# A change to a kernel

A Trainium2 kernel in Tile for eight cores. Each change is traced through the code before it is run; then its result is given, and at the end why.

## The inputs

From the reference program:

~~~python
kernel_name = 'mk_adj_resnorm_d2_adj_512_d5411a'
~~~

The reference program's inputs, by name, type and shape, before any split over the cores:

~~~text
x: bfloat16 [4096, 512]
adj: bfloat16 [4096, 4096]
L0_gnn_Wq: bfloat16 [512, 512]
L0_gnn_bq: bfloat16 [512]
L0_gnn_Wk: bfloat16 [512, 512]
L0_gnn_bk: bfloat16 [512]
L0_gnn_Wv: bfloat16 [512, 512]
L0_gnn_bv: bfloat16 [512]
L1_gnn_W1: bfloat16 [512, 128]
L1_gnn_b1: bfloat16 [128]
L1_gnn_W2: bfloat16 [128, 512]
L1_gnn_b2: bfloat16 [512]
~~~

## The kernel

This version passes the check below.

~~~python
from concourse import mybir
import concourse.bass as bass
from concourse.masks import make_identity
from concourse.dve_ops import TENSOR_ADD_SAT
from concourse.libnrt import PhysicalAddress, get_dma_mask_from_physical, logical_to_physical_core_id
BF = mybir.dt.bfloat16
F32 = mybir.dt.float32
I32 = mybir.dt.int32
ALU = mybir.AluOpType
AF = mybir.ActivationFunctionType
ENG = mybir.EngineType
CORES = ("core_a", "core_b", "hbm")
GROUPS = [list(range(8))]
EPS = 1e-5
HALF_SCALE = 0.5 / 512 ** 0.5
LAG = 10
NM = 32 - LAG
WARM = 6
NS = 30
CLAMP = 35.0
SUM_LO, SUM_HI = 1e-20, 1e30
PARTIES = [(0, (1, 2)), (0, (4, 5, 6)), (0, (3, 7)),
           (1, (0, 1, 2)), (1, (4, 5, 6)), (1, (3, 7)),
           (2, (0, 1, 2, 3, 4, 5, 6)), (2, (7,)),
           (3, (0, 1, 2, 3, 4, 5, 6)), (3, (7,))]
def party(v, rank):
    return [u == v and rank in ranks for u, ranks in PARTIES].index(True)
def input_shard_spec():
    return {"adj": (CORES, None), "L0_gnn_Wk": (None, CORES)}
def kernel(tc, ins, outs):
    nc = tc.nc
    x, adj = ins["x"], ins["adj"]
    out = outs[0]
    with tc.sbuf_pool(name="keep", bufs=1) as keep, tc.psum_pool(name="ps", bufs=8) as ps:
        def bank(shape, dt, name):
            return ps.tile(shape, dt, name=name, tag="bank")
        stage_cm = tc.sbuf_pool(name="stage", bufs=1)
        stage = stage_cm.__enter__()
        wq = keep.tile([128, 4, 512], BF, name="wq", tag="a")
        wk = stage.tile([128, 4, 64], BF, name="wk")
        xo = stage.tile([128, 4, 512], BF, name="xo")
        xs = stage.tile([128, 512], BF, name="xs")
        xq = stage.tile([128, 3, 4, 128], BF, name="xq")
        bq = stage.tile([128, 4], BF, name="bq")
        nc.scalar.dma_start(out=bq[:], in_=ins["L0_gnn_bq"][:].rearrange("(p k) -> p k", k=4))
        pid = nc.scalar.partition_id()
        def x_tiles(p):
            half = nc.s_assert_within(p >> 2, 0, 1)
            quarter = nc.s_assert_within(p & 3, 0, 3)
            v = x[:, :].rearrange("(s q p u) d -> q u p s d", s=4, q=2, u=4)
            return v[bass.ds(half, 1), bass.ds(quarter, 1)].rearrange("q u p s d -> p (q u s) d")
        nc.scalar.dma_start(out=xs[:], in_=x_tiles(pid)[:, 0, :])
        nc.scalar.dma_start(out=xo[:], in_=x[bass.ds(pid * 512, 512), :].rearrange("(p v) d -> p v d", v=4))
        eps = keep.tile([128, 1], F32, name="eps")
        nc.vector.memset(eps[:], EPS)
        e0 = stage.tile([128, 1], F32, name="e0")
        nc.scalar.activation(e0[:], eps[:], AF.Exp)
        nc.sync.dma_start(out=wk[:], in_=ins["L0_gnn_Wk"][:, :].rearrange("(p k) d -> p k d", k=4))
        for k in (0, 2):
            nc.sync.dma_start(out=wq[:, k:k + 2, :], in_=ins["L0_gnn_Wq"][:, :].rearrange("(p k) d -> p k d", k=4)[:, k:k + 2, :])
        ident = keep.tile([128, 128], BF, name="ident")
        make_identity(nc, ident[:])
        ones = keep.tile([128, 128], BF, name="ones")
        nc.vector.memset(ones[:], 1.0)
        warm = stage.tile([128, 512], BF, name="warm", tag="bv_r")
        nc.vector.memset(warm[:], 0.0)
        warm_ps = bank([128, 512], F32, "warm_ps")
        for _ in range(WARM):
            nc.tensor.matmul(warm_ps[:], lhsT=warm[:, 0:128], rhs=warm[:], start=True, stop=True)
        XT = keep.tile([128, 32, 512], BF, name="XT", tag="xt")
        xn = keep.tile([128, 32, 512], BF, name="xn")
        adjT = keep.tile([128, 32, 512], BF, name="adjT")
        PT = keep.tile([128, 32, 512], BF, name="PT")
        acc = keep.tile([128, 2, 512], F32, name="acc")
        nc.gpsimd.memset(acc[:], 0.0)
        qT = keep.tile([128, 4, 512], BF, name="qT")
        xoT = stage.tile([128, 4, 512], BF, name="xoT", tag="c")
        wvt = keep.tile([128, 4, 512], BF, name="wvt")
        w1 = keep.tile([128, 4, 128], BF, name="w1")
        w2 = keep.tile([128, 512], BF, name="w2")
        b1b = keep.tile([128, 128], BF, name="b1b")
        b2b = keep.tile([128, 512], BF, name="b2b")
        xb = keep.tile([128, 4, 512], F32, name="xb")
        sums = keep.tile([128, 4], F32, name="sums")
        rcp = keep.tile([128, 4], F32, name="rcp")
        ob = [keep.tile([128, 4, 128], BF, name=f"ob{v}") for v in range(4)]
        def load_quads(name, src, c0, as_=None):
            if as_ is None:
                as_ = stage.tile([128, 16, 128], BF, name=name, tag="as", bufs=3)
            for a in range(4):
                c1 = c0 + 128 * a
                nc.sync.dma_start(out=as_[32 * a:32 * a + 32],
                                  in_=src[:, c1:c1 + 128].rearrange("(b c) f -> c b f", c=32))
            return as_
        def load_adj(r, as_=None):
            return load_quads(f"as{r}", adj, 512 * r, as_)
        def xcols(t, d):
            return xn[:, t, :].rearrange("p (q u) -> p u q", u=4)[:, d, :]
        def load_xn(r, lo=0, hi=4):
            nc.sync.dma_start(out=xn[:, 4 * r + lo:4 * r + hi, :],
                              in_=x[512 * r:512 * r + 512, :].rearrange("(p v) d -> p v d", v=4)[:, lo:hi, :])
        def spread(dst, u, as_):
            nc.vector.transpose(out=dst.rearrange("p (b c) -> p b c", c=32),
                                in_=as_[:].rearrange("p b (q u) -> p b u q", u=4)[:, :, u, :])
        sends = {}
        def transpose_tile(s, tp=None):
            xm = stage.tile([128, 512], BF, name=f"xm{s}", tag="xm", bufs=2)
            if s == 0:
                for m in range(4):
                    nc.tensor.transpose(tp[:, m, :], xs[:].rearrange("p (q m) -> p m q", m=4)[:, m, :], ident[:])
                nc.scalar.copy(xm[:], tp[:].rearrange("p m q -> p (m q)"))
            else:
                nc.vector.transpose(out=xm[:].rearrange("p (u b c) -> p u b c", u=4, c=32),
                                    in_=xq[:, s - 1].rearrange("p b (q u) -> p u b q", u=4))
            sends[s] = xm
        def send_tile(cc, s):
            inc = cc.remote_dma_broadcast_einops(XT[:, 8 * s:8 * s + 8, :], sends[s][:], remote_sem=cc.sems[s],
                                                 repeat="R p f -> S p R f")
            cc.wait_inc(cc.sems[s], inc, acquire=[XT[:, 8 * s:8 * s + 8, :]])
        def scores(t, name, sp=None, ms=range(4)):
            if sp is None:
                sp = bank([128, 512], F32, name)
            for m in ms:
                nc.tensor.matmul(sp[:], lhsT=XT[:, t, 128 * m:128 * m + 128], rhs=qT[:, m, :], start=(m == 0), stop=(m == 3))
            return sp
        def row_sums(tag):
            sm = bank([128, 4], F32, f"sum_ps{tag}")
            srcs = [acb[:, h, :] for h in range(2)] + [PT[:, t, :] for t in range(NS, 32)]
            for v in range(4):
                for k, a in enumerate(srcs):
                    nc.tensor.matmul(sm[:, v:v + 1], lhsT=a.rearrange("p (q v) -> p v q", v=4)[:, v, :], rhs=ones[:, 0:1],
                                     start=(k == 0), stop=(k == len(srcs) - 1))
            return sm
        ORDER = {ENG.PE, ENG.DVE, ENG.Activation, ENG.SP}
        ms = stage.tile([128, 8, 256], BF, name="ms", tag="b")
        mu = stage.tile([64, 8, 16], BF, name="mu")
        with tc.collective(replica_groups=GROUPS, sems=6, shared_outs=[XT[:], ms[:], mu[:]]) as cc, tc.manual_schedule(engines=ORDER):
            pid_sp = nc.sync.partition_id()
            table = stage.tile([64, 16], BF, name="table")
            nc.vector.reduce_max(table[:], ident[0:64, 0:64].rearrange("p (j u) -> p j u", u=4), axis=mybir.AxisListType.X)
            pick = stage.tile([64, 4], BF, name="pick")
            nc.vector.reduce_max(pick[:], ident[0:64, 0:64].rearrange("p (j u) -> p u j", u=4), axis=mybir.AxisListType.X)
            mine = stage.tile([128, 64, 4], BF, name="mine")
            mine_u = stage.tile([64, 16], BF, name="mine_u")
            mp = [bank([128, 64], F32, f"mp{d}") for d in range(4)]
            for k in range(4):
                for d in range(4):
                    nc.tensor.matmul(mp[d][:], lhsT=wq[:, k, 128 * d:128 * d + 128], rhs=wk[:, k, :],
                                     start=(k == 0), stop=(k == 3))
            up = bank([64, 1], F32, "up")
            for k in range(4):
                nc.tensor.matmul(up[:], lhsT=wk[:, k, :], rhs=bq[:, k:k + 1], start=(k == 0), stop=(k == 3))
            def evac(on_act, dst, src):
                if on_act:
                    nc.scalar.copy(dst, src)
                else:
                    nc.vector.tensor_copy(dst, src)
            for d in range(4):
                evac(d % 2, mine[:, :, d], mp[d][:])
            uc = stage.tile([64, 1], F32, name="uc")
            nc.vector.tensor_copy(uc[:], up[:])
            nc.vector.tensor_scalar(out=mine_u[:], in0=table[:], scalar1=uc[:], scalar2=0.0, op0=ALU.mult, op1=ALU.add)
            inc = cc.remote_dma_broadcast_einops(ms[:], mine[:].rearrange("p i d -> p (i d)"), remote_sem=cc.sems[4], repeat="R p f -> S p R f")
            cc.wait_inc(cc.sems[4], inc, acquire=[ms[:]])
            inc = cc.remote_dma_broadcast_einops(mu[:], mine_u[:], remote_sem=cc.sems[5], repeat="R p f -> S p R f")
            cc.wait_inc(cc.sems[5], inc, acquire=[mu[:]])
            transpose_tile(0, bank([128, 4, 128], BF, "xt_ps0"))
            send_tile(cc, 0)
            as0 = stage.tile([128, 16, 128], BF, name="as0", tag="as", bufs=3)
            nc.gpsimd.tensor_copy(as0[:, 0, 0:1], sends[0][:, 0:1])
            staged = {0: load_adj(0, as0)}
            xt = x_tiles(pid_sp)
            def load_xq(s):
                for a in range(4):
                    nc.sync.dma_start(out=xq[32 * a:32 * a + 32, s - 1],
                                      in_=xt[:, s, 128 * a:128 * a + 128].rearrange("(b c) f -> c b f", c=32))
            load_xq(1)
            load_xn(0, 0, 2)
            staged[1] = load_adj(1)
            load_xn(0, 2, 4)
            u_sb = keep.tile([128, 4], F32, name="u_sb")
            nc.tensor.matmul(warm_ps[:], lhsT=warm[:, 0:128], rhs=warm[:], start=True, stop=True)
            for d in range(4):
                tp = bank([128, 4, 128], BF, f"xot_ps{d}")
                for v in range(4):
                    nc.tensor.transpose(tp[:, v, :], xo[:, v, 128 * d:128 * d + 128], ident[:])
                evac(d % 2 == 0, xoT[:, d, :].rearrange("p (q v) -> p v q", v=4), tp[:])
            qps = [bank([128, 512], F32, f"qp{m}") for m in range(4)]
            def qmm(m, d):
                nc.tensor.matmul(qps[m][:], lhsT=ms[:].rearrange("p r (j m d) -> p m d (r j)", m=4, d=4)[:, m, d], rhs=xoT[:, d, :],
                                 start=(d == 0), stop=(d == 3))
            for d in range(2):
                for m in range(4):
                    qmm(m, d)
            u_ps = bank([128, 4], F32, "u_ps")
            nc.tensor.matmul(u_ps[:], lhsT=mu[:].rearrange("p r j -> p (r j)"), rhs=pick[:], start=True, stop=True)
            nc.vector.tensor_scalar(out=u_sb[:], in0=u_ps[:], scalar1=HALF_SCALE, scalar2=0.0, op0=ALU.mult, op1=ALU.add)
            for m in range(4):
                qmm(m, 2)
                qmm(m, 3)
                if m % 2:
                    nc.scalar.activation(qT[:, m, :], qps[m][:], AF.Identity, bias=u_sb[:, m:m + 1], scale=HALF_SCALE)
                else:
                    nc.vector.tensor_scalar(out=qT[:, m, :], in0=qps[m][:], scalar1=HALF_SCALE, scalar2=u_sb[:, m:m + 1],
                                            op0=ALU.mult, op1=ALU.add)
            OT = None
            done = 0
            for t in range(32):
                r, u = divmod(t, 4)
                if t == 0:
                    spread(adjT[:, 0, :], 0, staged[0])
                    spread(adjT[:, 1, :], 1, staged[0])
                    bvb = stage.tile([128, 512], BF, name="bvb", tag="bv_r")
                if u == 0:
                    if r:
                        load_xn(r)
                    if r in (1, 3):
                        load_xq(2 + r // 2)
                    if r + 2 < 8:
                        staged[r + 2] = load_adj(r + 2)
                    if r == 3:
                        nc.sync.dma_start(out=bvb[:], in_=ins["L0_gnn_bv"][:].partition_broadcast(128))
                        nc.sync.dma_start(out=b2b[:], in_=ins["L1_gnn_b2"][:].partition_broadcast(128))
                        nc.sync.dma_start(out=b1b[:], in_=ins["L1_gnn_b1"][:].partition_broadcast(128))
                    if r == 6:
                        wv = load_quads("wv", ins["L0_gnn_Wv"], 0)
                    if r == 4:
                        nc.sync.dma_start(out=w1[:], in_=ins["L1_gnn_W1"][:, :].rearrange("(k p) d -> p k d", p=128))
                        nc.sync.dma_start(out=w2[:], in_=ins["L1_gnn_W2"][:, :])
                if t == 0:
                    first = [scores(e, f"s{e}", None, range(3)) for e in range(2)]
                    for e in range(2):
                        scores(e, None, first[e], (3,))
                sp = first[t] if t < 2 else scores(t, f"s{t}")
                if u % 2 == 0:
                    T = stage.tile([128, 2, 512], F32, name=f"T{t}", tag="T", bufs=2)
                nc.vector.custom_op(TENSOR_ADD_SAT, out=T[:, u % 2, :], in0=sp[:], in1=adjT[:, t, :], s0=CLAMP, s1=-3e38)
                if t in (1, 9, 17):
                    transpose_tile(1 + t // 8)
                    send_tile(cc, 1 + t // 8)
                for t2 in () if t == 0 else (2, 3) if t == 1 else (t + 2,) if t < 30 else ():
                    spread(adjT[:, t2, :], t2 % 4, staged[t2 // 4])
                if t in (27, 28, 30, 31):
                    u2 = (27, 28, 30, 31).index(t)
                    spread(wvt[:, u2, :], u2, wv)
                if t >= 30:
                    nc.scalar.activation(PT[:, t, :], T[:, u % 2, :], AF.Exp, scale=2.0)
                elif u % 2:
                    nc.scalar.activation(PT[:, t - 1:t + 1, :], T[:], AF.Exp, scale=2.0)
                    if t == NS - 1:
                        acb = stage.tile([128, 2, 512], BF, name="acb", tag="b")
                    if t < NS:
                        nc.gpsimd.tensor_tensor(out=acb[:] if t == NS - 1 else acc[:], in0=acc[:],
                                                in1=PT[:, t - 1:t + 1, :], op=ALU.add)
                if t == 18:
                    for v in range(4):
                        nc.gpsimd.tensor_tensor(out=xb[:, v, :], in0=xo[:, v, :], in1=bvb[:], op=ALU.add)
                if OT is None and t >= 5:
                    OT = [bank([128, 512], F32, f"OT{d}") for d in range(4)]
                if t >= 5:
                    target = min(NM, (2, 2, 4)[t - 5] if t < 8 else 4 + (t - 7) * (NM - 4) // 22)
                    while done < target:
                        for d in range(4):
                            nc.tensor.matmul(OT[d][:], lhsT=xcols(done, d), rhs=PT[:, done, :],
                                             start=(done == 0), stop=(done == NM - 1))
                        done += 1
                if done == NM and t == 29:
                    ots = keep.tile([128, 4, 512], F32, name="ots", tag="a")
                    for d in range(4):
                        if d % 2:
                            nc.vector.tensor_copy(ots[:, d, :], OT[d][:])
                        else:
                            nc.scalar.copy(ots[:, d, :], OT[d][:])
            assert done == NM, done
        def lag_bank(v):
            return bank([128, 4, 128], F32, f"lag{v}")
        def late_av(lp, v, d_range=range(4), t_range=range(NM, 32)):
            for d in d_range:
                for t in t_range:
                    nc.tensor.matmul(lp[:, d, :], lhsT=xcols(t, d),
                                     rhs=PT[:, t, :].rearrange("p (q v) -> p v q", v=4)[:, v, :],
                                     start=(t == NM), stop=(t == 31))
        def join(v, lp):
            nc.vector.tensor_tensor(out=ob[v][:], in0=lp[:], in1=ots[:].rearrange("p d (q v) -> p d v q", v=4)[:, :, v, :],
                                    op=ALU.add)
        with tc.manual_schedule(engines={ENG.PE}):
            lps = [lag_bank(v) for v in range(4)]
            for ts in (range(NM, 30), range(30, 32)):
                for v in range(4):
                    late_av(lps[v], v, (0,), ts)
            sm = row_sums("a")
            nc.vector.tensor_copy(sums[:], sm[:])
            ok = keep.tile([128, 4], BF, name="ok")
            ok2 = keep.tile([128, 4], BF, name="ok2")
            nc.vector.tensor_scalar(out=ok[:], in0=sums[:], scalar1=SUM_LO, scalar2=1.0, op0=ALU.is_ge, op1=ALU.mult)
            nc.vector.scalar_tensor_tensor(out=ok2[:], in0=sums[:], scalar=SUM_HI, in1=ok[:], op0=ALU.is_le, op1=ALU.mult)
            late_av(lps[0], 0, (1, 2, 3))
            join(0, lps[0])
            okp = bank([1, 1], F32, "ok_ps")
            for v in range(4):
                nc.tensor.matmul(okp[:], lhsT=ok2[:, v:v + 1], rhs=ones[:, 0:1], start=(v == 0), stop=(v == 3))
            flag = keep.tile([1, 1], I32, name="flag")
            nc.vector.tensor_scalar(out=flag[:], in0=okp[:], scalar1=511.5, scalar2=1.0, op0=ALU.is_lt, op1=ALU.mult)
            late_av(lps[1], 1, (1, 2, 3))
        bad = nc.values_load(flag[0:1, 0:1], engines=[ENG.PE, ENG.DVE, ENG.Activation, ENG.Pool, ENG.SP], min_val=0, max_val=1)
        with tc.If(bad > 0):
            rm = stage.tile([128, 2, 512], F32, name="rm", tag="T", bufs=2)
            R, mB = rm[:, 0, :], rm[:, 1, :]
            tmp2 = stage.tile([128, 2, 512], F32, name="tmp", tag="T", bufs=2)
            tmp, identf, mk = tmp2[:, 0, :], tmp2[:, 1, 0:128], tmp2[:, 1, 128:129]
            dg = stage.tile([128, 128], BF, name="dg", tag="bv_r")
            def at(tile, t):
                return tile[:, bass.ds(t, 1), :].rearrange("p o q -> p (o q)")
            def shifted(t, name):
                sp = bank([128, 512], F32, name)
                for m in range(4):
                    nc.tensor.matmul(sp[:], lhsT=at(XT, t)[:, 128 * m:128 * m + 128], rhs=qT[:, m, :],
                                     start=(m == 0), stop=(m == 3))
                nc.vector.tensor_tensor(out=tmp, in0=sp[:], in1=at(adjT, t), op=ALU.add)
            nc.vector.tensor_copy(identf, ident[:])
            nc.vector.memset(R, -3e38)
            with tc.For_i(0, 32, 1) as t:
                shifted(t, "f")
                nc.vector.tensor_tensor(out=R, in0=R, in1=tmp, op=ALU.max)
            with tc.For_i(0, 512, 128) as k:
                rp = bank([128, 128], F32, "rp")
                nc.vector.tensor_copy(tmp[:, 0:128], R[:, bass.ds(k, 128)])
                nc.tensor.transpose(rp[:], tmp[:, 0:128], identf)
                nc.vector.reduce_max(mk, rp[:], axis=mybir.AxisListType.X)
                nc.vector.tensor_scalar(out=dg[:], in0=ident[:], scalar1=mk, scalar2=0.0, op0=ALU.mult, op1=ALU.add)
                bpk = bank([128, 128], F32, "bpk")
                nc.tensor.matmul(bpk[:], lhsT=ones[:], rhs=dg[:], start=True, stop=True)
                nc.vector.tensor_copy(mB[:, bass.ds(k, 128)], bpk[:])
            nc.gpsimd.memset(acc[:], 0.0)
            nc.vector.memset(ots[:], 0.0)
            with tc.For_i(0, 32, 1) as t:
                shifted(t, "g")
                nc.vector.tensor_tensor(out=tmp, in0=tmp, in1=mB, op=ALU.subtract)
                nc.scalar.activation(at(PT, t), tmp, AF.Exp, scale=2.0)
                nc.gpsimd.tensor_tensor(out=acc[:, 0, :], in0=acc[:, 0, :], in1=at(PT, t), op=ALU.add)
                for d in range(4):
                    fo = bank([128, 512], F32, f"fo{d}")
                    nc.tensor.matmul(fo[:], lhsT=at(xn, t).rearrange("p (q u) -> p u q", u=4)[:, d, :], rhs=at(PT, t), start=True, stop=True)
                    nc.vector.tensor_tensor(out=ots[:, d, :], in0=ots[:, d, :], in1=fo[:], op=ALU.add)
            nc.vector.tensor_copy(acb[:, 0, :], acc[:, 0, :])
            sm2 = bank([128, 4], F32, "sum_psb")
            for v in range(4):
                nc.tensor.matmul(sm2[:, v:v + 1], lhsT=acb[:, 0, :].rearrange("p (q v) -> p v q", v=4)[:, v, :],
                                 rhs=ones[:, 0:1], start=True, stop=True)
            nc.vector.tensor_copy(sums[:], sm2[:])
            nc.vector.tensor_copy(ob[0][:], ots[:].rearrange("p d (q v) -> p d v q", v=4)[:, :, 0, :])
            for v in range(1, 4):
                nc.vector.memset(lps[v][:], 0.0)
            nc.gpsimd.memset(PT[:, NM:32, :], 0.0)
        nc.vector.reciprocal(rcp[:], sums[:])
        join(1, lps[1])
        stage_cm.__exit__(None, None, None)
        with tc.sbuf_pool(name="late", bufs=1) as late:
            Y = [late.tile([128, 8, 128], BF, name=f"Y{v}") for v in range(4)]
            H = [late.tile([128, 8, 128], BF, name=f"H{v}") for v in range(4)]
            fin_all = keep.tile([128, 4, 8, 512], BF, name="fin", tag="xt")
            fin = [fin_all[:, v] for v in range(4)]
            x1b = [late.tile([128, 512], BF, name=f"x1b{v}") for v in range(4)]
            def stats(z, name, n=2):
                st = late.tile([128, 6], F32, name=f"st{name}", tag="st", bufs=2)
                mv = late.tile([128, 2], F32, name=f"mv{name}", tag=f"mv{name[0]}", bufs=n)
                rstd = late.tile([128, 1], F32, name=f"rs{name}", tag=f"rs{name[0]}", bufs=n)
                nc.vector.bn_stats(out=st[:], in_=z[:])
                nc.vector.bn_aggr(out=mv[:], in_=st[:])
                nc.scalar.activation(rstd[:], mv[:, 1:2], AF.Abs_reciprocal_sqrt, bias=eps[:])
                return mv, rstd
            def project(v):
                wp = bank([128, 512], F32, f"wp{v}")
                for d in range(4):
                    nc.tensor.matmul(wp[:], lhsT=ob[v][:, d, :], rhs=wvt[:, d, :], start=(d == 0), stop=(d == 3))
                return wp
            with tc.collective(replica_groups=GROUPS, sems=18,
                               shared_outs=[t[:] for t in Y + H] + [fin_all[:]]) as cc:
                x1 = [None] * 4
                x1T = [None] * 4
                z, mvs, rstds = [None] * 4, [None] * 4, [None] * 4
                def first_z(v, wp):
                    z[v] = late.tile([128, 512], F32, name=f"z{v}")
                    nc.vector.scalar_tensor_tensor(out=z[v][:], in0=wp[:], scalar=rcp[:, v:v + 1], in1=xb[:, v, :],
                                                   op0=ALU.mult, op1=ALU.add)
                def first_stats(v):
                    mvs[v], rstds[v] = stats(z[v], f"a{v}", 4)
                def first_norm(v):
                    x1[v] = late.tile([128, 512], BF, name=f"x1_{v}", tag="x1", bufs=2)
                    nc.vector.tensor_scalar(out=x1[v][:], in0=z[v][:], scalar1=mvs[v][:, 0:1], scalar2=rstds[v][:],
                                            op0=ALU.subtract, op1=ALU.mult)
                def add_b2(v):
                    nc.vector.tensor_scalar(out=z[v][:], in0=z[v][:], scalar1=mvs[v][:, 0:1], scalar2=rstds[v][:],
                                            op0=ALU.subtract, op1=ALU.mult)
                    nc.vector.tensor_tensor(out=x1b[v][:], in0=z[v][:], in1=b2b[:], op=ALU.add)
                def turn(v):
                    tp = bank([128, 4, 128], BF, f"x1t_ps{v}")
                    for k in range(4):
                        nc.tensor.transpose(tp[:, k, :], x1[v][:, 128 * k:128 * k + 128], ident[:])
                    x1T[v] = late.tile([128, 4, 128], BF, name=f"x1T{v}", tag="x1T", bufs=2)
                    nc.scalar.copy(x1T[v][:], tp[:])
                def send_y(v):
                    yp = bank([128, 128], F32, f"yp{v}")
                    for k in range(4):
                        nc.tensor.matmul(yp[:], lhsT=x1T[v][:, k, :], rhs=w1[:, k, :], start=(k == 0), stop=(k == 3))
                    yb = late.tile([128, 128], BF, name=f"yb{v}")
                    nc.scalar.copy(yb[:], yp[:])
                    inc = cc.remote_dma_broadcast_einops(Y[v][:], yb[:], remote_sem=cc.sems[v], repeat="R p f -> S p R f")
                    cc.wait_inc(cc.sems[v], inc, acquire=[Y[v][:]])
                order = tc.manual_schedule(engines={ENG.PE, ENG.DVE, ENG.Activation})
                order.__enter__()
                first_z(0, project(0))
                first_stats(0)
                late_av(lps[2], 2, (1, 2, 3))
                first_norm(0)
                join(2, lps[2])
                wp1 = project(1)
                turn(0)
                first_z(1, wp1)
                late_av(lps[3], 3, (1, 2))
                send_y(0)
                first_stats(1)
                first_norm(1)
                late_av(lps[3], 3, (3,))
                join(3, lps[3])
                wp2 = project(2)
                turn(1)
                wp3 = project(3)
                send_y(1)
                first_z(2, wp2)
                first_stats(2)
                first_z(3, wp3)
                first_norm(2)
                adjv = adjT[:].rearrange("p t (q v) -> p t v q", v=4)
                hp = [bank([128, 128], F32, f"hp{v}") for v in range(4)]
                def pass1(u, v):
                    if u == 0:
                        nc.tensor.matmul(hp[v][:], lhsT=ident[:], rhs=b1b[:], start=True, stop=False)
                    for r in range(8):
                        nc.tensor.matmul(hp[v][:], lhsT=adjv[:, 4 * r + u, v, :], rhs=Y[u][:, r, :],
                                         start=False, stop=(u == 3 and r == 7))
                    if u == 3:
                        hb = late.tile([128, 128], BF, name=f"hb{v}")
                        nc.scalar.activation(hb[:], hp[v][:], AF.Relu)
                        return cc.remote_dma_broadcast_einops(H[v][:], hb[:], remote_sem=cc.sems[4 + v],
                                                              repeat="R p f -> S p R f")
                for v in range(3):
                    pass1(0, v)
                turn(2)
                first_stats(3)
                first_norm(3)
                pass1(0, 3)
                pass1(1, 0)
                send_y(2)
                turn(3)
                pass1(1, 1)
                pass1(1, 2)
                send_y(3)
                for v in range(4):
                    add_b2(v)
                for u, vs in ((1, (3,)), (2, range(3)), (3, range(3)), (2, (3,)), (3, (3,))):
                    for v in vs:
                        inc = pass1(u, v)
                for v in range(4):
                    cc.wait_inc(cc.sems[4 + v], inc, acquire=[H[v][:]])
                order.__exit__(None, None, None)
                order = tc.manual_schedule(engines={ENG.PE})
                order.__enter__()
                outv = out[:, :].rearrange("(r p v) d -> v p r d", p=128, v=4)
                res = [fin[v][:, 0, :] for v in range(4)]
                op, gp, gb = [None] * 4, [None] * 4, [None] * 4
                def residual(v):
                    op[v] = bank([128, 512], F32, f"op{v}")
                    nc.tensor.matmul(op[v][:], lhsT=ident[:], rhs=x1b[v][:], start=True, stop=False)
                def pass2(u, v, rs=range(8)):
                    if u == 0 and rs[0] == 0:
                        gp[v] = bank([128, 128], F32, f"gp{v}")
                    for r in rs:
                        nc.tensor.matmul(gp[v][:], lhsT=H[u][:, r, :], rhs=adjv[:, 4 * r + u, v, :],
                                         start=(u == 0 and r == 0), stop=(u == 3 and r == 7))
                    if u == 3:
                        gb[v] = late.tile([128, 128], BF, name=f"gb{v}", tag="gb", bufs=2)
                        nc.scalar.copy(gb[v][:], gp[v][:])
                def project2(v):
                    nc.tensor.matmul(op[v][:], lhsT=gb[v][:], rhs=w2[:], start=False, stop=True)
                def finish(v):
                    mv, rstd = stats(op[v], f"b{v}")
                    nc.vector.tensor_scalar(out=res[v], in0=op[v][:], scalar1=mv[:, 0:1], scalar2=rstd[:],
                                            op0=ALU.subtract, op1=ALU.mult)
                    for arm in tc.SwitchCoreId([ENG.Pool, ENG.Activation, ENG.SP], n=128):
                        rank = arm.logical % 8
                        if rank == 0:
                            if v == 0:
                                nc.scalar.dma_start(out=outv[v][:, 0, :], in_=res[v])
                            continue
                        root = int(logical_to_physical_core_id(arm.logical - rank))
                        pa = PhysicalAddress.from_phys(root)
                        cc.remote_dma(fin[v][:, rank, :], res[v], remote_sem=cc.sems[8 + party(v, rank)], pid=pa.pnc,
                                      routing_id=pa.rid,
                                      dma_engine_mask=get_dma_mask_from_physical(int(arm.pa.phys), root))
                for u, v, rs in ((0, 0, range(8)), (0, 1, range(4)), (1, 0, range(8)), (0, 1, range(4, 6)),
                                 (2, 0, range(8)), (3, 0, range(8))):
                    pass2(u, v, rs)
                for v in range(4):
                    residual(v)
                    if v == 0:
                        pass2(0, 1, range(6, 8))
                        pass2(1, 1, range(2))
                    elif v < 3:
                        pass2(0, v + 1, range(4))
                    project2(v)
                    finish(v)
                    if v < 3:
                        for u in range(4):
                            if v or u:
                                pass2(u, v + 1, range((4 if v else 2) if u == (0 if v else 1) else 0, 8))
                order.__exit__(None, None, None)
                for arm in tc.SwitchCoreId([ENG.Pool, ENG.SP], n=128):
                    if arm.logical % 8:
                        continue
                    base = arm.logical
                    root = int(arm.pa.phys)
                    n = {k: bin(get_dma_mask_from_physical(int(logical_to_physical_core_id(base + k)), root)).count("1")
                         for k in range(1, 8)}
                    for v, ranks in PARTIES:
                        a, b = ranks[0], ranks[-1] + 1
                        step = ranks[1] - a if len(ranks) > 1 else 1
                        cc.wait_inc(cc.sems[8 + party(v, a)], sum(n[k] for k in ranks if k),
                                    acquire=[fin[v][:, max(a, 1):b:step, :]])
                        nc.sync.dma_start(out=outv[v][:, a:b:step, :], in_=fin[v][:, a:b:step, :])
~~~

## The check

Each version is built for the chip and then run in the instruction-level simulator with its race detector on. The run must end, and the outputs must be finite and agree with the reference within bounds. A version can fail by a data race, a semaphore race, a deadlock, NaN or inf, wrong values, a read of memory that it has not written, or a refusal by the build. The simulator fills memory that was never written with NaN and refuses most reads of bytes that still belong to an earlier tile. Tile gives a tile its slot at its first write; tiles of one tag take their slots in the order in which the code first writes them, while other ready work may be reordered; a deadlock over slots is found when the kernel is built. The race detector takes semaphore waits and drains, with what follows from them, as order. Queue order serves between TensorE's matmuls and transposes, except in the row-tile case below; on another engine it does not order a compute instruction's write after an earlier compute instruction's read, whatever the distance. It also counts as data races, when nothing orders them, two engines on one PSUM bank and 32-partition quadrant, reads included; two matmuls from different row tiles of one tiling mode into one bank and quadrant; and two Pool instructions in which different Q7 cores both read or both write the same 16 partitions, the cores being counted from each operand's start partition. A wait on an engine's compute instruction covers its earlier compute instructions. Most reads of SBUF or PSUM bytes last written under another tensor's name are refused, padding included.

## Change 1, to the kernel above

~~~diff
--- before.py
+++ after.py
@@ -21,7 +21,7 @@
 SUM_LO, SUM_HI = 1e-20, 1e30
 PARTIES = [(0, (1, 2)), (0, (4, 5, 6)), (0, (3, 7)),
            (1, (0, 1, 2)), (1, (4, 5, 6)), (1, (3, 7)),
-           (2, (0, 1, 2, 3, 4, 5, 6)), (2, (7,)),
+           (2, (0, 1, 2)), (2, (4, 5, 6)), (2, (3, 7)),
            (3, (0, 1, 2, 3, 4, 5, 6)), (3, (7,))]
 def party(v, rank):
     return [u == v and rank in ranks for u, ranks in PARTIES].index(True)
@@ -374,7 +374,7 @@
                 for d in range(4):
                     nc.tensor.matmul(wp[:], lhsT=ob[v][:, d, :], rhs=wvt[:, d, :], start=(d == 0), stop=(d == 3))
                 return wp
-            with tc.collective(replica_groups=GROUPS, sems=18,
+            with tc.collective(replica_groups=GROUPS, sems=11,
                                shared_outs=[t[:] for t in Y + H] + [fin_all[:]]) as cc:
                 x1 = [None] * 4
                 x1T = [None] * 4
@@ -495,7 +495,7 @@
                             continue
                         root = int(logical_to_physical_core_id(arm.logical - rank))
                         pa = PhysicalAddress.from_phys(root)
-                        cc.remote_dma(fin[v][:, rank, :], res[v], remote_sem=cc.sems[8 + party(v, rank)], pid=pa.pnc,
+                        cc.remote_dma(fin[v][:, rank, :], res[v], remote_sem=cc.sems[party(v, rank)], pid=pa.pnc,
                                       routing_id=pa.rid,
                                       dma_engine_mask=get_dma_mask_from_physical(int(arm.pa.phys), root))
                 for u, v, rs in ((0, 0, range(8)), (0, 1, range(4)), (1, 0, range(8)), (0, 1, range(4, 6)),
@@ -525,6 +525,6 @@
                     for v, ranks in PARTIES:
                         a, b = ranks[0], ranks[-1] + 1
                         step = ranks[1] - a if len(ranks) > 1 else 1
-                        cc.wait_inc(cc.sems[8 + party(v, a)], sum(n[k] for k in ranks if k),
+                        cc.wait_inc(cc.sems[party(v, a)], sum(n[k] for k in ranks if k),
                                     acquire=[fin[v][:, max(a, 1):b:step, :]])
                         nc.sync.dma_start(out=outv[v][:, a:b:step, :], in_=fin[v][:, a:b:step, :])
~~~

### Trace

1. The diff, hunk by hunk.
 - `PARTIES`: the v=2 entries change from two groups to three, `(0,1,2)`, `(4,5,6)`, `(3,7)`. The list grows from 10 to 11, and v=3 moves to indices 9 and 10.
 - The second `tc.collective`: `sems=18` becomes `sems=11`.
 - `finish`: the remote semaphore of the `fin` send goes from `8 + party` to `party`.
 - The last loop: the root's `wait_inc` for `fin` makes the same move. No tile, bank, pool tag or PSUM shape changes.

2. The new index map. v=0: ranks 1,2 use 0; ranks 4,5,6 use 1; ranks 3,7 use 2. v=1: ranks 1,2 use 3; ranks 4,5,6 use 4; ranks 3,7 use 5. v=2: ranks 1,2 use 6; ranks 4,5,6 use 7; ranks 3,7 use 8. v=3: ranks 1..6 use 9; rank 7 uses 10. The largest index is 10, so `sems=11` is enough and no index leaves the list.

3. The new output slices. For `(2, (4,5,6))`: a=4, b=7, step=1, rows 4..6. For `(2, (3,7))`: a=3, b=8, step=4, rows 3 and 7. For `(2, (0,1,2))`: the acquire is 1:3 and the store 0:3; row 0 is the root's own `res[2]`. All eight rows are stored once, and each count sums `n[k]` over exactly the senders of that party. v=0 still skips row 0's double write in no new way. Coverage and counts agree.

4. Other users of these semaphores in this collective. `send_y` broadcasts to `Y[v]` on `cc.sems[v]`, indices 0..3, with a wait. `pass1(3, v)` broadcasts to `H[v]` on `cc.sems[4 + v]`, indices 4..7, with waits in `cc.wait_inc(cc.sems[4 + v], inc, acquire=[H[v][:]])`. So on the root, sems 0..7 now count two streams each, while 8..10 count only `fin`.

5. Question for 0..3: can a `fin` increment reach the root before its Y wait is met? A peer's first `finish(0)` reads `op[0]`, after `project2(0)`, which needs `gb[0]`, hence `pass2(u, 0)` for u = 0..3 and `H[u][:, r, :]` for all r, root's rows included. The root sends its H only from `hb[v]`, after `pass1` has read `Y[0]` to `Y[3]`, which the root's four Y waits acquire. The chain root Y wait, root H send, peer H wait, peer `fin` send closes 0..3.

6. Question for 4..7: does the same chain order the root's H wait before a peer's `fin`? Take sem 4. The root waits there for `H[0]` from all its senders. Rank 4 adds to the same semaphore in `finish(1)`, through `party(1, 4)` = 4. Rank 4's send needs every rank's H to have landed at rank 4. That includes the root's H sends, but those come from `pass1`, which reads only Y, `adjT`, `ident` and `b1b`, never H. The root's wait on `H[0]` stands after all the H sends in the code, and no message leaves the root after that wait for a peer to depend on.

7. A concrete schedule. Rank 7's `H[0]` has reached rank 4 but not yet the root. Rank 4 finishes `pass2`, `project2` and `finish(1)` and adds to the root's sem 4. The root's H target can then be reached with rank 7's part missing, and `H[0][:, 7, :]` would be read early. Arrival of one broadcast at rank 4 says nothing of its arrival at the root. The Trainium skill's DMA page gives the same hazard for two DMAs in flight on one semaphore: increments of the later one can fill the earlier one's count.

8. The other indices. Sem 5 joins `H[1]` with v=1 ranks 3,7; sem 6 joins `H[2]` with v=2 ranks 1,2; sem 7 joins `H[3]` with v=2 ranks 4,5,6. Each has the same gap. A likely timing, with the `fin` sends much later than H, leaves values right, but timing is not order by semaphore or drain.

9. Whether `wait_inc` counts cumulatively is not in the printed lines. In either form the H wait on 4..7 can be met by `fin` increments, so the finding does not depend on it. No deadlock shows: the total of increments equals the total waited for.

10. Weighing. The split of v=2 is consistent, and sems 0..3 are closed by the data chain. Sems 4..7 are not: different increments can meet the root's H wait. A detector that goes by order would report this even where the values come out right. A data race on `H` would be the consequence, behind the semaphore finding. The forecast is a semaphore race.

Verdict before the run: it fails with a semaphore race (chance of passing: 9 in 100).

### Result

The version failed with a semaphore race.

~~~text
concourse.bass_interp.WorkerRaceCondition: Worker process crashed during simulation: 1 (exit code 1)
Worker 1 raised bass_rust.SemaphoreRace: core 5 (I-1591) increments semaphore 111:collective_10_88 from 16 to 24 and is ordered neither after PE (I-8806)'s wait for it >= 16 nor after core 0 (I-1314) (incremented it to 2), core 5 (I-1314) (incremented it to 4), core 6 (I-1314) (incremented it to 6), core 3 (I-1314) (incremented it to 8), core 2 (I-1314) (incremented it to 10), core 7 (I-1314) (incremented it to 12), core 4 (I-1314) (incremented it to 14), core 1 (I-1314) (incremented it to 16), which that wait counted: on hardware it may land first and be what that wait saw instead.
~~~

## Why change 1 failed

Another version passed the same check. Against the failing version:

~~~diff
--- before.py
+++ after.py
@@ -24,7 +24,8 @@
            (2, (0, 1, 2)), (2, (4, 5, 6)), (2, (3, 7)),
            (3, (0, 1, 2, 3, 4, 5, 6)), (3, (7,))]
 def party(v, rank):
-    return [u == v and rank in ranks for u, ranks in PARTIES].index(True)
+    k = [u == v and rank in ranks for u, ranks in PARTIES].index(True)
+    return k if k < 4 else 4 + k
 def input_shard_spec():
     return {"adj": (CORES, None), "L0_gnn_Wk": (None, CORES)}
 def kernel(tc, ins, outs):
@@ -374,7 +375,7 @@
                 for d in range(4):
                     nc.tensor.matmul(wp[:], lhsT=ob[v][:, d, :], rhs=wvt[:, d, :], start=(d == 0), stop=(d == 3))
                 return wp
-            with tc.collective(replica_groups=GROUPS, sems=11,
+            with tc.collective(replica_groups=GROUPS, sems=15,
                                shared_outs=[t[:] for t in Y + H] + [fin_all[:]]) as cc:
                 x1 = [None] * 4
                 x1T = [None] * 4
~~~

The message reports the root's semaphore going from 16 to 24 through core 5's I-1591, which is not ordered after a PE wait for >= 16. That wait counted one I-1314 from each of eight cores: 8 × 2 = 16.

That is an H broadcast plus a `fin` send, because `sems[8 + party(v, rank)]` became `sems[party(v, rank)]` while `pass1` still uses `cc.sems[4 + v]`. Core 5 shares index 4 (`H[0]`, v=1) or 7 (`H[3]`, v=2); the message names no tile, so it does not say which.

Core 5's `finish` follows its own reads of all H. No later message tells core 5 that the root's PE has passed its H wait. The rule, from the message, is that an increment must be ordered after a wait it could satisfy, or after the increments counted there.

In the repair, `return k if k < 4 else 4 + k` with `sems=15` moves indices 4..10 to 8..14. H no longer shares a semaphore, so this is a cure. Indices 0..3 stay on Y's semaphores, ordered by the root's H sends.

An early fill would need one core's H push to reach the root later than core 5's whole `pass2` and `finish`. The message's "may land first" is a possibility; no run shows it. On a chip nothing but timing would keep the two apart.

The trace in hindsight. Step 6 decided it: rank 4 and core 5 are in the same party, and no message leaves the root after its H wait. Step 4's overlap holds on recount: 0..3 with Y, 4..7 with H, 8..10 with `fin` alone. Step 7's schedule fits the message's numbers: seven H pushes give 14, and one `fin` adds 8, reaching 22 against a target of 16; the missing push itself is not run.

The near version's pass settles step 5, since it keeps `fin` on 0..3. Step 9 left `wait_inc` to unseen lines: it only announces a count, and the H reads carry the wait, as the message's PE shows. The data race of step 10 was not reported.

To carry over. When a remote send is moved onto a semaphore that an earlier exchange used, check that each sender's increment depends on a message the receiver sends after its wait for that exchange, or is ordered after the increments that this wait counts. Here Y had such a message, in the H sends, and H had none.
